# A change to a kernel

A Trainium2 kernel in raw Bass for eight cores. Each change is traced through the code before it is run; then its result is given, and at the end why.

## The inputs

From the reference program:

~~~python
kernel_name = 'mk_macaron_d1_jaxref_1024_b067bb'
def setup_inputs(seed: int = 0):
    np.random.seed(seed)
    _w = jnp.asarray
    def _L0_attn_setup():
        import jax, jax.numpy as jnp
        import numpy as np
        B, N, D, H = (2, 2048, 1024, 16)
        HD = D // H
        SCALING = (D / H) ** 0.5
        EPS = 1e-05
        key = jax.random.key(seed)
        k1, k2, k3 = jax.random.split(key, 3)
        return {'z': jax.random.normal(k1, (B, N, D), dtype=jnp.float32), 'ln_scale': jnp.ones((D,), dtype=jnp.float32), 'ln_bias': jnp.zeros((D,), dtype=jnp.float32), 'w_qkv': jax.random.normal(k2, (D, 3 * D), dtype=jnp.float32) * D ** (-0.5), 'w_proj': jax.random.normal(k3, (D, D), dtype=jnp.float32) * D ** (-0.5), 'b_proj': jnp.zeros((D,), dtype=jnp.float32)}
    _L0_attn_in = _L0_attn_setup()
    def _L0_ffn_setup():
        import jax, jax.numpy as jnp
        import numpy as np
        DIM = 1024
        HEADS = 8
        NUM_EXPERTS = 65536
        NUM_KEYS = 256
        DIM_KEY = 512
        TOPK = 16
        def _rmsnorm(v, g):
            scale = jnp.sqrt(jnp.asarray(v.shape[-1], v.dtype))
            n = jnp.maximum(jnp.linalg.norm(v, axis=-1, keepdims=True), 1e-12)
            return v / n * g * scale
        key = jax.random.key(seed)
        ks = jax.random.split(key, 6)
        B, N = (2, 512)
        x = jax.random.normal(ks[0], (B, N, DIM), dtype=jnp.float32)
        gamma = jnp.ones((DIM,), dtype=jnp.float32)
        wq = jax.random.normal(ks[1], (2 * HEADS * DIM_KEY, DIM), dtype=jnp.float32) * 0.02
        keys = jax.random.normal(ks[2], (HEADS, NUM_KEYS, 2, DIM_KEY), dtype=jnp.float32) * 0.02
        table_down = jax.random.normal(ks[3], (NUM_EXPERTS, DIM), dtype=jnp.float32) * 0.02
        table_up = jax.random.normal(ks[4], (NUM_EXPERTS, DIM), dtype=jnp.float32) * 0.02
        return {'x': x, 'gamma': gamma, 'wq': wq, 'keys': keys, 'table_down': table_down, 'table_up': table_up}
    _L0_ffn_in = _L0_ffn_setup()
    _d = {
        "L0_attn_z": _L0_attn_in["z"],
        "L0_attn_ln_scale": _L0_attn_in["ln_scale"],
        "L0_attn_ln_bias": _L0_attn_in["ln_bias"],
        "L0_attn_w_qkv": _L0_attn_in["w_qkv"],
        "L0_attn_w_proj": _L0_attn_in["w_proj"],
        "L0_attn_b_proj": _L0_attn_in["b_proj"],
        "L0_ffn_gamma": _L0_ffn_in["gamma"],
        "L0_ffn_wq": _L0_ffn_in["wq"],
        "L0_ffn_keys": _L0_ffn_in["keys"],
        "L0_ffn_table_down": _L0_ffn_in["table_down"],
        "L0_ffn_table_up": _L0_ffn_in["table_up"],
    }
    _x0 = _d["L0_attn_z"]
    _d["L0_attn_z"] = jax.random.normal(jax.random.fold_in(jax.random.key(seed), 1), (8, 2048, 1024), dtype=_x0.dtype)
    del _x0
    return _d
~~~

## The kernel

This version passes the check below. Parts that the changes do not touch are left out, as marked.

~~~python
import math
import numpy as np
import concourse.bass as bass
import concourse.mybir as mybir
from concourse.bass_utils import run_bass_kernel_spmd
from contextlib import ExitStack
F32 = mybir.dt.float32
BF16 = mybir.dt.bfloat16
U16 = mybir.dt.uint16
U32 = mybir.dt.uint32
U8 = mybir.dt.uint8
AF = mybir.ActivationFunctionType
OP = mybir.AluOpType
AX = mybir.AxisListType
P = 128
LN_EPS = 1e-5
T = 2048
NT = 16
NB = 4
# ... lines 20 to 23 left out
D = 1024
DC = 8
FH = 8
NK = 256
DK = 512
DKC = 4
PH = 16
# ... lines 31 to 39 stand in the diff
        self.n = 0
    def up(self, inst, by=1):
        inst.then_inc(self.s, by)
        self.n += by
        return self.n
def build_nc():
    nc = bass.Bass("TRN2", target_bir_lowering=False)
    z_in = nc.dram_tensor("z_in", [T, D], F32, kind="ExternalInput").ap()
    fused32 = nc.dram_tensor("fused32", [NEXP, EW], F32, kind="ExternalInput").ap()
    wqT_d = nc.dram_tensor("wqT", [D, 2 * FH * DK], F32, kind="ExternalInput").ap()
    keysT_d = nc.dram_tensor("keysT", [PH, DK, NK], F32, kind="ExternalInput").ap()
    wq_a = nc.dram_tensor("wq_a", [D, D], F32, kind="ExternalInput").ap()
    wk_a = nc.dram_tensor("wk_a", [D, D], F32, kind="ExternalInput").ap()
    wv_a = nc.dram_tensor("wv_a", [D, D], F32, kind="ExternalInput").ap()
    w_proj = nc.dram_tensor("w_proj", [D, D], F32, kind="ExternalInput").ap()
    rowv = nc.dram_tensor("rowv", [5, D], F32, kind="ExternalInput").ap()
# ... lines 56 to 61 stand in the diff
        def sb(name, shape, dt):
            return ctx.enter_context(nc.sbuf_tensor(name, shape, dt))
        def psum(name, shape, dt=F32):
# ... lines 65 to 71 stand in the diff
        bproj_b = sb("bproj_b", [P, D], F32)
        ramp16 = sb("ramp16", [P, 16], F32)
        ident = sb("ident", [P, P], BF16)
        ones1 = sb("ones1", [1, P], BF16)
# ... lines 76 to 86 stand in the diff
            esz = {BF16: 2, U16: 2, F32: 4, U32: 4, U8: 1}[dt]
            nb = int(np.prod(shape[1:])) * esz
            o = cursor[0]
            assert o + nb <= AR2B
            cursor[0] = (o + nb + 127) // 128 * 128
            v = ar2[:, o:o + nb].bitcast(dt)
            if len(shape) == 2:
                return v
            return v.rearrange("p (a z) -> p a z", a=shape[1])
        wqs = [carve([P, DC, 512], BF16) for _ in range(2)]
        keyss = [carve([P, DKC, NK], BF16) for _ in range(2)]
        xn_fm = carve([P, DC, TB], BF16)
# ... lines 99 to 105 left out
        p16 = carve([P, 16], U16)
        absel = carve([P, 32], U16)
        ohq = carve([P, 256], F32)
        usel = carve([P, 16], F32)
# ... lines 110 to 125 stand in the diff
        vP = carve([P, NT, 132], BF16)
        kaug = carve([P, T], BF16)
        qaug = carve([P, T], BF16)
        expT = carve([P, 4, 512], BF16)
        wstr = [carve([P, DC, P], BF16) for _ in range(2)]
# ... lines 131 to 137 left out
        pwb = [carve([P, DC, 512], BF16) for _ in range(2)]
        ps_tr = psum("ps_tr", [P, 1024], BF16)
        ps_q = [psum(f"ps_q{i}", [P, 512], F32) for i in range(2)]
        ps_s = [psum(f"ps_s{i}", [P, 512], F32) for i in range(2)]
# ... lines 142 to 170 stand in the diff
                for side in range(2):
                    if side == 0:
                        e.wait_ge(a_ev.s, 8 * (hp + 1))
                        if hp:
# ... lines 175 to 177 left out
                    lo = side * 64
                    a_ag.up(e.dma_start(out=qaug[0:64, :], in_=qTp[lo:lo + 64, :]), 16)
                    a_ag.up(e.dma_start(out=kaug[0:64, :], in_=kTp[lo:lo + 64, :]), 16)
# ... lines 181 to 189 left out
                        out=qaug[64:65, :], in_=negm_dram[side:side + 1, :]), 16)
                    for qb in range(NQB):
                        k = (hp * 2 + side) * NQB + qb
                        e.wait_ge(a_oe.s, k + 1)
# ... lines 194 to 209 stand in the diff
                if g >= 2:
# ... lines 211 to 217 stand in the diff
                wld[g % 2].up(e.dma_start(
                    out=keyss[g % 2][:, :, :],
                    in_=keysT_d[ph].rearrange("(a p) m -> p a m", p=P)), 16)
                rows = NEXP // CONV
                for ch in range(2 * g, min(2 * g + 2, CONV)):
                    cvt.up(e.dma_start(
                        out=fusedbf[ch * rows:(ch + 1) * rows, :],
                        in_=fused32[ch * rows:(ch + 1) * rows, :]), 16)
        def pool_gather(e, c, b):
            for t in range(b * NTB, (b + 1) * NTB):
# ... lines 228 to 247 stand in the diff
                    elif k == 1:
                        e.wait_ge(a_pw.s, 8 * hp + 4)
                    else:
# ... lines 251 to 257 left out
            for half in range(2):
                o_ld.up(e.dma_start(
                    out=pwb[half][:, :, :],
                    in_=w_proj[:, half * 512:(half + 1) * 512].rearrange("(a p) m -> p a m", p=P)), 16)
        @block.gpsimd
        def _(e):
            idl.up(e.dma_start(out=ident[:], in_=ident_in), 16)
            ones.up(e.memset(ones1[:], 1.0))
            for b in range(NB):
                pool_route(e, 0, b)
            e.wait_ge(cvt.s, 16 * CONV)
            for b in range(NB):
# ... lines 270 to 272 left out
            for b in range(NB):
                if b + 1 < NB:
                    pool_route(e, 1, b + 1)
                pool_gather(e, 1, b)
        def pe_route(e, c, b):
            for tt in range(NTB):
                t = b * NTB + tt
                k = c * NT + t
                e.wait_ge(f_xn.s, k + 1)
                if k:
                    e.wait_ge(f_fm.s, k)
                if c:
                    e.wait_ge(a_fm.s, NT)
                for cc in range(DC):
                    i = e.transpose(ps_tr[:, cc * 128:(cc + 1) * 128],
                                    xn_tok[:, t, cc * 128:(cc + 1) * 128], ident[:])
                f_tr.up(i)
            e.wait_ge(f_fm.s, (c * NB + b + 1) * NTB)
            for ph in range(PH):
                g = (c * NB + b) * PH + ph
                par = g % 2
                e.wait_ge(wld[par].s, 32 * (g // 2 + 1) + (16 * 12 if c else 0))
                for dkc in range(DKC):
                    if g * DKC + dkc >= 2:
                        e.wait_ge(f_aq.s, g * DKC + dkc - 1)
                    for kk in range(DC):
                        i = e.matmul(ps_q[dkc % 2][:, 0:TB],
                                     wqs[par][:, kk, dkc * 128:(dkc + 1) * 128],
                                     xn_fm[:, kk, :], start=(kk == 0), stop=(kk == DC - 1))
                    f_pq.up(i)
                for tt in range(NTB):
# ... lines 304 to 306 left out
                    for dkc in range(DKC):
                        if tt == 0:
                            e.wait_ge(f_aq.s, g * DKC + dkc + 1)
                        i = e.matmul(ps_s[tt % 2][:, 0:NK],
                                     qT[:, dkc, tt * 128:(tt + 1) * 128],
# ... lines 312 to 340 stand in the diff
                for which in range(2):
                    e.wait_ge(wld[par].s, 32 * NB * PH // 2 + 48 * (hp // 2) + 16 * (which + 1))
                    for tb in range(NQB):
                        k = hp * 8 + which * 4 + tb
                        if k >= 2:
                            e.wait_ge(a_ev.s, k - 1)
                        if hp and which == 0:
                            e.wait_ge(a_z.s, hp * 16)
# ... lines 349 to 355 stand in the diff
                e.wait_ge(a_ag.s, 64 * hp + 32)
                if hp:
                    e.wait_ge(a_oe.s, 8 * hp)
                for t in range(NT):
                    for tkb in range(NQB):
                        for side in range(2):
# ... lines 362 to 364 left out
                            bank = (ps_q if tkb % 2 == 0 else ps_s)[side]
                            lo = side * 64
                            i = e.matmul(bank[:], qTp[lo:lo + 64, t * 128:(t + 1) * 128],
                                         kTp[lo:lo + 64, tkb * 512:(tkb + 1) * 512],
                                         start=True, stop=True, tile_position=(lo, 0))
                            a_sc.up(i)
                e.wait_ge(wld[par].s, 32 * NB * PH // 2 + 48 * (hp // 2) + 48)
                e.wait_ge(a_mx.s, 128 * (hp + 1))
                for t in range(NT):
                    n = hp * NT + t
# ... lines 375 to 381 stand in the diff
                for side in range(2):
                    vofs = 66 * side
                    e.wait_ge(a_nr.s, 16 * (hp * 2 + side + 1))
                    e.wait_ge(a_ko.s, hp * 2 + side + 1)
                    for qb in range(NQB):
                        kq = (hp * 2 + side) * NQB + qb
                        pvps = ps_x1 if kq % 2 == 0 else ps_s[0]
                        for step in range(NT + 1):
                            if step < NT:
# ... lines 391 to 393 left out
                                i = e.matmul(
                                    ps_acc[:, (step % 2) * 512:(step % 2 + 1) * 512],
# ... lines 396 to 409 left out
                        i = e.matmul(ps_q[0][0:64, :], ones1[:, 0:64], zrowb[0:1, :],
                                     start=True, stop=True)
                        a_bz.up(i)
            for t in range(NT):
                for half in range(2):
                    if t == 0 and half == 0:
                        e.wait_ge(o_ld.s, 32)
# ... lines 417 to 440 stand in the diff
                for dkc in range(DKC):
                    e.wait_ge(f_pq.s, g * DKC + dkc + 1)
                    f_aq.up(e.activation(out=qT[:, dkc, :], in_=ps_q[dkc % 2][:, 0:TB],
                                         func=AF.Copy))
            for m in range((c * NB + b) * NTB * FH, (c * NB + b + 1) * NTB * FH):
# ... lines 446 to 478 stand in the diff
                        else:
                            a_ev.up(e.activation(out=kTp[:, tb * 512:(tb + 1) * 512],
                                                 in_=ps_q[tb % 2][:], func=AF.Copy))
                for n in range(hp * 128, (hp + 1) * 128):
                    e.wait_ge(a_s2.s, n + 1)
                    if n >= 4:
                        e.wait_ge(a_pj.s, n - 3)
                    a_ex.up(e.activation(out=expT[:, n % 4, :],
                                         in_=ps_acc[:, (n % 2) * 512:(n % 2 + 1) * 512],
# ... lines 488 to 536 stand in the diff
            oy = (FH + h) * 16
            v.up(e.tensor_tensor(
                out=grid[:], in0=sxsy[:, tt, ox:ox + 16].unsqueeze(2).to_broadcast([P, 16, 16]),
                in1=sxsy[:, tt, oy:oy + 16].unsqueeze(1).to_broadcast([P, 16, 16]), op=OP.add))
# ... lines 541 to 552 left out
            v.up(e.tensor_scalar(out=absel[:, 0:16], in0=p16[:], scalar1=4, scalar2=None,
                                 op0=OP.logical_shift_right, op1=OP.bypass))
            e.wait_ge(v.s, v.n)
            v.up(e.tensor_scalar(out=absel[:, 16:32], in0=p16[:], scalar1=15, scalar2=None,
                                 op0=OP.bitwise_and, op1=OP.bypass))
            for lo, off, dst in ((0, ox, usel), (16, oy, wsel)):
                e.wait_ge(v.s, v.n)
                v.up(e.tensor_tensor(
                    out=ohq[:],
                    in0=absel[:, lo:lo + 16].unsqueeze(2).to_broadcast([P, 16, 16]),
                    in1=ramp16[:].unsqueeze(1).to_broadcast([P, 16, 16]), op=OP.is_equal))
                e.wait_ge(v.s, v.n)
                v.up(e.tensor_tensor(
                    out=ohq[:], in0=ohq[:],
                    in1=ixiy[:, tt, off:off + 16].unsqueeze(1).to_broadcast([P, 16, 16]),
                    op=OP.mult))
                e.wait_ge(v.s, v.n)
                v.up(e.tensor_reduce(out=dst[:], in_=ohq[:].rearrange("p (a z) -> p a z", a=16),
                                     axis=AX.X, op=OP.add))
            e.wait_ge(v.s, v.n)
            v.up(e.scalar_tensor_tensor(out=eidf[:], in0=usel[:], scalar=256.0, in1=wsel[:],
                                        op0=OP.mult, op1=OP.add))
            e.wait_ge(v.s, v.n)
            v.up(e.tensor_copy(out=eid[:, t, h, :], in_=eidf[:]))
            f_nm.up(e.tensor_scalar(out=stat[:, 21:22], in0=v16[:, 0:1], scalar1=-1.0,
                                    scalar2=None, op0=OP.mult, op1=OP.bypass))
            e.wait_ge(f_ex.s, k + 1)
            v.up(e.reciprocal(out=stat[:, 23:24], in_=stat[:, 22:23]))
            e.wait_ge(v.s, v.n)
            i = e.tensor_scalar(out=wgt[:, t, h, :], in0=ew16[:], scalar1=stat[:, 23:24],
                                scalar2=None, op0=OP.mult, op1=OP.bypass)
            if h == FH - 1:
                f_rt.up(i)
                e.wait_ge(f_rt.s, c * NT + t + 1)
# ... lines 587 to 589 left out
        def dve_route(e, c, b):
            for tt in range(NTB):
                k = c * NT + b * NTB + tt
                e.wait_ge(f_tr.s, k + 1)
                f_fm.up(e.tensor_copy(out=xn_fm[:, :, tt * 128:(tt + 1) * 128],
                                      in_=ps_tr[:].rearrange("p (a z) -> p a z", a=DC)))
            for ph in range(PH):
                g = (c * NB + b) * PH + ph
# ... lines 598 to 613 left out
                    v.up(e.max_index(out=ixiy[:, tt, o1 + 8:o1 + 16],
                                     in_max=sxsy[:, tt, o1 + 8:o1 + 16], in_values=scr256[:]))
            e.wait_ge(v.s, v.n)
# ... lines 617 to 682 stand in the diff
                for t in range(NT):
                    for tkb in range(NQB):
                        for side in range(2):
                            n = (hp * NT + t) * 8 + tkb * 2 + side
                            bank = (ps_q if tkb % 2 == 0 else ps_s)[side]
# ... lines 688 to 690 left out
                            a_mx.up(e.tensor_scalar(
                                out=junkb[:, 512:1024], in0=bank[:], scalar1=1.0, scalar2=-1e30,
                                op0=OP.mult, op1=OP.max,
                                accum_out=m4[:, side * 4 + tkb:side * 4 + tkb + 1]))
                    e.wait_ge(a_mx.s, (hp * NT + t + 1) * 8)
                    for side in range(2):
                        if a_ng.n:
                            e.wait_ge(a_ng.s, a_ng.n)
                        v.up(e.tensor_reduce(out=stat[:, 24:25], in_=m4[:, side * 4:side * 4 + 4],
                                             axis=AX.X, op=OP.max))
# ... lines 701 to 703 left out
                        a_ng.up(e.tensor_scalar(out=negm2[:, side, t:t + 1], in0=stat[:, 24:25],
                                                scalar1=-1.0, scalar2=None, op0=OP.mult,
                                                op1=OP.bypass))
# ... lines 707 to 710 left out
                for t in range(NT):
                    e.wait_ge(a_pv.s, hp * NT + t + 1)
                    v.up(e.tensor_copy(out=vP[:, t, 0:64], in_=ps_q[t % 2][:, 0:64]))
                    a_ve.up(e.tensor_copy(out=vP[:, t, 66:130], in_=ps_q[t % 2][:, 64:128]))
                for side in range(2):
# ... lines 716 to 718 left out
                    for qb in range(NQB):
# ... lines 720 to 722 left out
                        v.up(e.reciprocal(out=zrowf[0:1, :], in_=pvps[64:65, :]))
# ... lines 724 to 726 left out
                        a_z.up(e.tensor_copy(out=zi_sb[0:64, :], in_=ps_q[0][0:64, :]))
                        e.wait_ge(a_z.s, 2 * kq + 2)
                        if kq:
                            e.wait_ge(a_od.s, 16 * kq)
# ... lines 731 to 760 stand in the diff
                    dve_route(e, 1, b + 1)
                dve_gather(e, 1, b)
        @block.tensor
        def _(e):
            e.wait_ge(idl.s, 16)
            for b in range(NB):
                pe_route(e, 0, b)
            for b in range(NB):
# ... lines 769 to 771 left out
            for b in range(NB):
                if b + 1 < NB:
# ... lines 774 to 776 left out
def _host_prep(inputs):
    w_qkv = np.asarray(inputs["L0_attn_w_qkv"], dtype=np.float32)
    H, HD = 16, 64
    cols = np.arange(D)
# ... lines 781 to 784 left out
    wqT = np.ascontiguousarray(np.asarray(inputs["L0_ffn_wq"], np.float32).T)
# ... lines 786 to 788 left out
    fused32 = np.ascontiguousarray(np.concatenate(
        [np.asarray(inputs["L0_ffn_table_down"], np.float32),
         np.asarray(inputs["L0_ffn_table_up"], np.float32)], axis=1))
    rowv = np.zeros((5, D), np.float32)
# ... lines 793 to 797 left out
    ident = np.eye(P, dtype=np.float32)
    w_proj = np.ascontiguousarray(np.asarray(inputs["L0_attn_w_proj"], np.float32))
    shared = dict(fused32=fused32, wqT=wqT, keysT=keysT, wq_a=wq_a, wk_a=wk_a,
                  wv_a=wv_a, w_proj=w_proj, rowv=rowv, ident_in=ident)
    return shared
def kernel(**inputs):
# ... lines 804 to 807 left out
    for cidx in range(ncore):
        m = dict(shared)
        m["z_in"] = np.ascontiguousarray(z[cidx])
# ... lines 811 to 813 left out
    out = np.stack([np.asarray(r["x_out"], np.float32) for r in res.results])
    return out
~~~

## The check

Each version is built for the chip and then run in the instruction-level simulator with its race detector on. The run must end, and the outputs must be finite and agree with the reference within bounds. A version can fail by a data race, a semaphore race, a deadlock, NaN or inf, wrong values, a read of memory that it has not written, or a refusal by the build. The simulator fills memory that was never written with NaN and refuses most reads of bytes that still belong to an earlier tile. The race detector takes semaphore waits and drains, with what follows from them, as order. Queue order serves between TensorE's matmuls and transposes, except in the row-tile case below; on another engine it does not order a compute instruction's write after an earlier compute instruction's read, whatever the distance. It also counts as data races, when nothing orders them, two engines on one PSUM bank and 32-partition quadrant, reads included; two matmuls from different row tiles of one tiling mode into one bank and quadrant; and two Pool instructions in which different Q7 cores both read or both write the same 16 partitions, the cores being counted from each operand's start partition. A wait on an engine's compute instruction covers its earlier compute instructions. Most reads of SBUF or PSUM bytes last written under another tensor's name are refused, padding included.

## Change 1, to the kernel above

~~~diff
--- before.py
+++ after.py
@@ -31,9 +31,13 @@
 NP = 8
 CONV = 64
 SLOTS = 128
-GR = 6
+GR = 12
+GG = 4
+NG = SLOTS // GG
+NJ = 5
+ND = 8
 NQB = 4
-AR2B = 75 * 1024
+AR2B = 112 * 1024
 class Sem:
     def __init__(self, nc, ctx, name):
         self.s = ctx.enter_context(nc.semaphore(name))
@@ -56,6 +60,8 @@
     ident_in = nc.dram_tensor("ident_in", [P, P], F32, kind="ExternalInput").ap()
     fusedbf = nc.dram_tensor("fusedbf", [NEXP, EW], BF16, kind="Internal").ap()
     negm_dram = nc.dram_tensor("negm_dram", [2, T], BF16, kind="Internal").ap()
+    xa_d = nc.dram_tensor("xa_d", [T, D], F32, kind="Internal").ap()
+    x2_d = nc.dram_tensor("x2_d", [T, D], F32, kind="Internal").ap()
     x_out = nc.dram_tensor("x_out", [T, D], F32, kind="ExternalOutput").ap()
     ctx = ExitStack()
     with ctx:
@@ -65,7 +71,6 @@
             return ctx.enter_context(nc.psum_tensor(name, shape, dt))
         def sem(name):
             return Sem(nc, ctx, name)
-        X = sb("X", [P, NT, D], F32)
         gamma_b = sb("gamma_b", [P, D], F32)
         lns_b = sb("lns_b", [P, D], F32)
         lnb_b = sb("lnb_b", [P, D], F32)
@@ -76,11 +81,14 @@
         eid = sb("eid", [P, NT, FH, 16], U32)
         wgt = sb("wgt", [P, NT, FH, 16], F32)
         junkb = sb("junkb", [P, 1024], BF16)
+        xt = [sb(f"xt{i}", [P, D], F32) for i in range(2)]
+        yt = [sb(f"yt{i}", [P, D], F32) for i in range(2)]
+        ztmp = sb("ztmp", [P, D], F32)
         stat = sb("stat", [P, 32], F32)
         kconst = sb("kconst", [P, 2], F32)
         ar1 = sb("ar1", [P, NT * D * 2], U8)
         xn_tok = ar1[:, :].bitcast(BF16).rearrange("p (a b) -> p a b", a=NT)
-        zn_fm = ar1[:, :].bitcast(BF16).rearrange("p (a b) -> p a b", a=DC)
+        zn_fm = ar1[:, :].bitcast(BF16).rearrange("p (a c b) -> p a c b", a=NT, c=DC)
         ar2 = sb("ar2", [P, AR2B], U8)
         cursor = [0]
         def carve(shape, dt):
@@ -110,16 +118,14 @@
         wsel = carve([P, 16], F32)
         eidf = carve([P, 16], F32)
         ew16 = carve([P, 16], F32)
-        ztmp = carve([P, D], F32)
         gbuf = carve([P, GR, EW], BF16)
+        junkg = carve([P, NJ, D], BF16)
         hbuf = carve([P, SLOTS], F32)
-        hgel = [carve([P, 1], F32) for _ in range(2)]
-        hg = carve([P, SLOTS], F32)
-        diag2 = [carve([P, P], BF16) for _ in range(2)]
+        hgel = carve([P, SLOTS], F32)
+        hg = [carve([P, SLOTS], F32) for _ in range(2)]
+        diag = carve([P, ND, P], BF16)
         cursor[0] = 0
         O_fm = carve([P, DC, T], BF16)
-        az = carve([P, D], F32)
-        aupd = carve([P, D], F32)
         attn_base = cursor[0]
         qTp = carve([P, T], BF16)
         kTp = carve([P, T], BF16)
@@ -142,29 +148,28 @@
         ps_acc = psum("ps_acc", [P, 1024], F32)
         ps_x1 = psum("ps_x1", [P, 512], F32)
         ld = sem("ld")
-        st = sem("st")
+        xl = [sem("xl0"), sem("xl1")]
+        xs = [sem("xs0"), sem("xs1")]
         idl = sem("idl")
         ones = sem("ones")
         cvt = sem("cvt")
         kc = sem("kc")
         v = sem("v")
-        f_var, f_std, f_z, f_sq, f_nrm, f_xn = [
-            sem(n) for n in ("f_var", "f_std", "f_z", "f_sq", "f_nrm", "f_xn")]
+        f_w, f_sq, f_nx, f_xn = [sem(n) for n in ("f_w", "f_sq", "f_nx", "f_xn")]
         f_tr, f_fm, f_pq, f_aq, f_ps, f_vs = [
             sem(n) for n in ("f_tr", "f_fm", "f_pq", "f_aq", "f_ps", "f_vs")]
         f_nm, f_ex, f_rt = [sem(n) for n in ("f_nm", "f_ex", "f_rt")]
         wld = [sem("wld0"), sem("wld1")]
         gt = [sem(f"gt{r}") for r in range(GR)]
-        g_dot, g_gel, g_hg, g_dg, g_up, g_acc, g_x = [
-            sem(n) for n in ("g_dot", "g_gel", "g_hg", "g_dg", "g_up", "g_acc", "g_x")]
-        a_var, a_std, a_zn, a_tr, a_fm = [
-            sem(n) for n in ("a_var", "a_std", "a_zn", "a_tr", "a_fm")]
+        g_dot, g_gel, g_hg, g_dg, g_up, g_acc = [
+            sem(n) for n in ("g_dot", "g_gel", "g_hg", "g_dg", "g_up", "g_acc")]
+        a_xa, a_zn, a_tr, a_fm = [sem(n) for n in ("a_xa", "a_zn", "a_tr", "a_fm")]
         a_pw, a_ev, a_ag, a_ko, a_sc, a_mx, a_nd, a_nr = [
             sem(n) for n in ("a_pw", "a_ev", "a_ag", "a_ko", "a_sc", "a_mx", "a_nd", "a_nr")]
         a_ng, a_pv, a_ve, a_s2, a_ex, a_pj, a_z, a_bz, a_oe, a_od = [
             sem(n) for n in ("a_ng", "a_pv", "a_ve", "a_s2", "a_ex", "a_pj", "a_z", "a_bz",
                              "a_oe", "a_od")]
-        o_ld, o_p, o_e, o_x = [sem(n) for n in ("o_ld", "o_p", "o_e", "o_x")]
+        o_ld, o_p, o_x = [sem(n) for n in ("o_ld", "o_p", "o_x")]
         block = ctx.enter_context(nc.Block())
         def sync_attn(e):
             for hp in range(NP):
@@ -194,16 +199,56 @@
                         a_od.up(e.dma_start(
                             out=O_fm[side * 64:(side + 1) * 64, hp, qb * 512:(qb + 1) * 512],
                             in_=oev[0:64, :]), 16)
+        def load_x(e, k, src, t):
+            xl[k % 2].up(e.dma_start(out=xt[k % 2][:], in_=src[t * P:(t + 1) * P, :]), 16)
+        def store_y(e, k, dst, t):
+            xs[k % 2].up(e.dma_start(out=dst[t * P:(t + 1) * P, :], in_=yt[k % 2][:]), 16)
         @block.sync
         def _(e):
-            ld.up(e.dma_start(out=X[:], in_=z_in.rearrange("(t p) d -> p t d", p=P)), 16)
             for i, buf in enumerate((gamma_b, lns_b, lnb_b, bproj_b)):
                 ld.up(e.dma_start(out=buf[:], in_=rowv[i:i + 1, :].to_broadcast([P, D])), 16)
             ld.up(e.dma_start(out=ramp16[:], in_=rowv[4:5, 0:16].to_broadcast([P, 16])), 16)
+            for t in range(NT):
+                if t >= 2:
+                    e.wait_ge(f_nx.s, t - 1)
+                load_x(e, t, z_in, t)
+            for t in range(NT):
+                e.wait_ge(f_nx.s, min(NT, NT - 1 + t))
+                if t >= 2:
+                    e.wait_ge(g_acc.s, t - 1)
+                load_x(e, NT + t, z_in, t)
+                if t:
+                    e.wait_ge(a_xa.s, t)
+                    store_y(e, t - 1, xa_d, t - 1)
+            e.wait_ge(a_xa.s, NT)
+            store_y(e, NT - 1, xa_d, NT - 1)
             sync_attn(e)
-            e.wait_ge(g_x.s, 2 * NT)
-            st.up(e.dma_start(out=x_out.rearrange("(t p) d -> p t d", p=P), in_=X[:]), 16)
-            e.wait_ge(st.s, 16)
+            e.wait_ge(xs[0].s, 16 * NT // 2)
+            e.wait_ge(xs[1].s, 16 * NT // 2)
+            for t in range(NT):
+                if t >= 2:
+                    e.wait_ge(o_x.s, 2 * (t - 1))
+                else:
+                    e.wait_ge(g_acc.s, NT - 1 + t)
+                load_x(e, 2 * NT + t, xa_d, t)
+                if t:
+                    e.wait_ge(o_x.s, 2 * t)
+                    store_y(e, NT + t - 1, x2_d, t - 1)
+            e.wait_ge(o_x.s, 2 * NT)
+            store_y(e, 2 * NT - 1, x2_d, NT - 1)
+            e.wait_ge(xs[0].s, 16 * NT)
+            e.wait_ge(xs[1].s, 16 * NT)
+            for t in range(NT):
+                if t >= 2:
+                    e.wait_ge(g_acc.s, NT + t - 1)
+                load_x(e, 3 * NT + t, x2_d, t)
+                if t:
+                    e.wait_ge(g_acc.s, NT + t)
+                    store_y(e, 2 * NT + t - 1, x_out, t - 1)
+            e.wait_ge(g_acc.s, 2 * NT)
+            store_y(e, 3 * NT - 1, x_out, NT - 1)
+            e.wait_ge(xs[0].s, 16 * NT * 3 // 2)
+            e.wait_ge(xs[1].s, 16 * NT * 3 // 2)
         def pool_route(e, c, b):
             for ph in range(PH):
                 g = (c * NB + b) * PH + ph
@@ -211,7 +256,7 @@
                     e.wait_ge(f_ps.s, NTB * (g - 1))
                 if g == NB * PH:
                     e.wait_ge(o_p.s, 2 * NT)
-                    e.wait_ge(o_x.s, NT)
+                    e.wait_ge(o_x.s, 2 * NT)
                 wld[g % 2].up(e.dma_start(
                     out=wqs[g % 2][:, :, :],
                     in_=wqT_d[:, ph * 512:(ph + 1) * 512].rearrange("(a p) m -> p a m", p=P)), 16)
@@ -228,20 +273,20 @@
                 e.wait_ge(f_rt.s, c * NT + t + 1)
                 for s in range(SLOTS):
                     n = (c * NT + t) * SLOTS + s
-                    if n >= GR:
-                        e.wait_ge(g_dot.s, n - GR + 1)
-                        e.wait_ge(g_up.s, n - GR + 1)
-                    gt[n % GR].up(e.indirect_dma_start(
+                    i = e.indirect_dma_start(
                         out=gbuf[:, n % GR, :], out_offset=None, in_=fusedbf,
                         in_offset=bass.IndirectOffsetOnAxis(
-                            ap=eid[:, t, s // 16, s % 16:s % 16 + 1], axis=0)), 16)
+                            ap=eid[:, t, s // 16, s % 16:s % 16 + 1], axis=0))
+                    if n >= GR and s % GG == 0:
+                        i._wait_ge(g_up.s, n - GR + GG)
+                    gt[n % GR].up(i, 16)
         def pool_attn(e):
             for hp in range(NP):
                 par = hp % 2
                 for k, wt in enumerate((wq_a, wk_a, wv_a)):
                     if k == 0:
                         if hp == 0:
-                            e.wait_ge(g_x.s, NT)
+                            e.wait_ge(g_acc.s, NT)
                             e.wait_ge(a_fm.s, NT)
                         else:
                             e.wait_ge(a_pj.s, 128 * hp)
@@ -312,29 +357,32 @@
                                      keyss[par][:, dkc, :],
                                      start=(dkc == 0), stop=(dkc == DKC - 1))
                     f_ps.up(i)
+        def pe_zn(e, t):
+            e.wait_ge(a_zn.s, t + 1)
+            if t:
+                e.wait_ge(a_fm.s, t)
+            for cc in range(DC):
+                i = e.transpose(ps_tr[:, cc * 128:(cc + 1) * 128],
+                                junkb[:, cc * 128:(cc + 1) * 128], ident[:])
+            a_tr.up(i)
         def pe_gather(e, c, b):
             for t in range(b * NTB, (b + 1) * NTB):
                 k = c * NT + t
                 for s in range(SLOTS):
                     n = k * SLOTS + s
-                    e.wait_ge(g_dg.s, n + 1)
                     if s == 0 and k:
                         e.wait_ge(g_acc.s, k)
+                    if c == 0 and t and s == 32:
+                        pe_zn(e, t - 1)
+                    e.wait_ge(g_dg.s, n + 1)
                     for half in range(2):
-                        i = e.matmul(ps_acc[:, half * 512:(half + 1) * 512], diag2[n % 2][:],
+                        i = e.matmul(ps_acc[:, half * 512:(half + 1) * 512], diag[:, n % ND, :],
                                      gbuf[:, n % GR, D + half * 512:D + (half + 1) * 512],
                                      start=(s == 0), stop=(s == SLOTS - 1),
                                      skip_group_check=True)
                     g_up.up(i)
         def pe_attn(e):
-            for t in range(NT):
-                e.wait_ge(a_zn.s, t + 1)
-                if t:
-                    e.wait_ge(a_fm.s, t)
-                for cc in range(DC):
-                    i = e.transpose(ps_tr[:, cc * 128:(cc + 1) * 128],
-                                    junkb[:, cc * 128:(cc + 1) * 128], ident[:])
-                a_tr.up(i)
+            pe_zn(e, NT - 1)
             e.wait_ge(a_fm.s, NT)
             for hp in range(NP):
                 par = hp % 2
@@ -349,7 +397,7 @@
                             e.wait_ge(a_ve.s, hp * NT)
                         for kk in range(DC):
                             i = e.matmul(ps_q[tb % 2][:], wstr[par][:, kk, :],
-                                         zn_fm[:, kk, tb * 512:(tb + 1) * 512],
+                                         zn_fm[:, 4 * tb:4 * tb + 4, kk, :],
                                          start=(kk == 0), stop=(kk == DC - 1))
                         a_pw.up(i)
                 e.wait_ge(a_ev.s, 8 * (hp + 1))
@@ -375,7 +423,7 @@
                     if n >= 2:
                         e.wait_ge(a_ve.s, n - 1)
                     for kk in range(DC):
-                        i = e.matmul(ps_q[t % 2][:, 0:128], zn_fm[:, kk, t * 128:(t + 1) * 128],
+                        i = e.matmul(ps_q[t % 2][:, 0:128], zn_fm[:, t, kk, :],
                                      wstr[par][:, kk, :], start=(kk == 0), stop=(kk == DC - 1))
                     a_pv.up(i)
                 e.wait_ge(a_ve.s, (hp + 1) * NT)
@@ -417,24 +465,14 @@
                         e.wait_ge(a_od.s, 64 * 16)
                         e.wait_ge(a_z.s, 128)
                     if t:
-                        e.wait_ge(o_e.s, 2 * (t - 1) + half + 1)
+                        e.wait_ge(o_x.s, 2 * (t - 1) + half + 1)
                     for kk in range(DC):
                         i = e.matmul(ps_q[half][:], O_fm[:, kk, t * 128:(t + 1) * 128],
                                      pwb[half][:, kk, :], start=(kk == 0), stop=(kk == DC - 1))
                     o_p.up(i)
-        def act_norm(e, c):
-            for t in range(NT):
-                k = c * NT + t
-                e.wait_ge(f_var.s, k + 1)
-                if k == 0:
-                    e.wait_ge(kc.s, 2)
-                f_std.up(e.activation(out=stat[:, 14:15], in_=stat[:, 13:14], func=AF.Sqrt,
-                                      bias=kconst[:, 0:1]))
-                e.wait_ge(f_z.s, k + 1)
-                f_sq.up(e.activation(out=junkb[:, 0:D], in_=ztmp[:], func=AF.Square,
-                                     accum_out=stat[:, 16:17]))
-                e.wait_ge(f_sq.s, k + 1)
-                f_nrm.up(e.activation(out=stat[:, 17:18], in_=stat[:, 16:17], func=AF.Sqrt))
+        def act_sqrt(e):
+            e.wait_ge(f_w.s, f_sq.n + 1)
+            f_sq.up(e.activation(out=stat[:, 16:18], in_=stat[:, 14:16], func=AF.Sqrt))
         def act_route(e, c, b):
             for ph in range(PH):
                 g = (c * NB + b) * PH + ph
@@ -446,33 +484,41 @@
                 e.wait_ge(f_nm.s, m + 1)
                 f_ex.up(e.activation(out=ew16[:], in_=v16[:], func=AF.Exp, bias=stat[:, 21:22],
                                      accum_out=stat[:, 22:23]))
+        def act_diag(e, n0, t):
+            for n in range(n0, n0 + GG):
+                if n >= ND:
+                    e.wait_ge(g_up.s, n - ND + 1)
+                g_dg.up(e.activation(out=diag[:, n % ND, :], in_=ident[:], func=AF.Copy,
+                                     scale=hg[t % 2][:, n % SLOTS:n % SLOTS + 1]))
+        def act_zn(e, t):
+            e.wait_ge(a_tr.s, t + 1)
+            a_fm.up(e.activation(out=zn_fm[:, t, :, :],
+                                 in_=ps_tr[:].rearrange("p (a z) -> p a z", a=DC), func=AF.Copy))
         def act_gather(e, c, b):
             for t in range(b * NTB, (b + 1) * NTB):
-                for s in range(SLOTS + 1):
-                    n = (c * NT + t) * SLOTS + s
-                    if s < SLOTS:
-                        e.wait_ge(g_dot.s, n + 1)
-                        if n >= 2:
-                            e.wait_ge(g_hg.s, n - 1)
-                        g_gel.up(e.activation(out=hgel[n % 2][:], in_=hbuf[:, s:s + 1],
-                                              func=AF.Gelu))
-                    if s >= 1:
-                        m = n - 1
-                        e.wait_ge(g_hg.s, m + 1)
-                        if m >= 2:
-                            e.wait_ge(g_up.s, m - 1)
-                        g_dg.up(e.activation(out=diag2[m % 2][:], in_=ident[:], func=AF.Copy,
-                                             scale=hg[:, s - 1:s]))
+                for j in range(NG):
+                    g = (c * NT + t) * NG + j
+                    e.wait_ge(g_dot.s, GG * (g + 1))
+                    g_gel.up(e.activation(out=hgel[:, j * GG:(j + 1) * GG],
+                                          in_=hbuf[:, j * GG:(j + 1) * GG], func=AF.Gelu))
+                    if j:
+                        e.wait_ge(g_hg.s, g)
+                        act_diag(e, GG * (g - 1), t)
+                    if c == 0 and t and j == 3:
+                        act_sqrt(e)
+                    if c == 0 and t and j == 32 // GG + 1:
+                        act_zn(e, t - 1)
+                e.wait_ge(g_hg.s, g + 1)
+                act_diag(e, GG * g, t)
         def act_attn(e):
-            for k in range(2 * NT):
-                e.wait_ge(a_var.s, k + 1)
-                a_std.up(e.activation(out=stat[:, 14:15], in_=stat[:, 13:14], func=AF.Sqrt,
-                                      bias=kconst[:, 0:1]))
+            act_sqrt(e)
+            act_zn(e, NT - 1)
             for hp in range(NP):
                 for which in range(2):
                     for tb in range(NQB):
                         e.wait_ge(a_pw.s, hp * 8 + which * 4 + tb + 1)
                         if which == 0:
+                            e.wait_ge(kc.s, 1)
                             a_ev.up(e.activation(out=qTp[:, tb * 512:(tb + 1) * 512],
                                                  in_=ps_q[tb % 2][:], func=AF.Copy,
                                                  scale=kconst[:, 1:2]))
@@ -488,49 +534,49 @@
                                          func=AF.Exp))
         @block.scalar
         def _(e):
-            act_norm(e, 0)
+            for t in range(NT):
+                act_sqrt(e)
             for b in range(NB):
                 act_route(e, 0, b)
             for b in range(NB):
                 act_gather(e, 0, b)
             act_attn(e)
-            act_norm(e, 1)
+            for t in range(NT):
+                act_sqrt(e)
             act_route(e, 1, 0)
             for b in range(NB):
                 if b + 1 < NB:
                     act_route(e, 1, b + 1)
                 act_gather(e, 1, b)
-        def dve_norm(e, c):
-            for t in range(NT):
-                k = c * NT + t
-                if c == 0 and t == 0:
-                    e.wait_ge(ld.s, 96)
-                if c:
-                    e.wait_ge(o_x.s, t + 1)
-                v.up(e.bn_stats(out=stat[:, 0:6], in_=X[:, t, 0:512]))
-                v.up(e.bn_stats(out=stat[:, 6:12], in_=X[:, t, 512:1024]))
-                e.wait_ge(v.s, v.n)
-                f_var.up(e.bn_aggr(out=stat[:, 12:14], in_=stat[:, 0:12]))
-                e.wait_ge(f_std.s, k + 1)
-                v.up(e.reciprocal(out=stat[:, 15:16], in_=stat[:, 14:15]))
-                e.wait_ge(v.s, v.n)
-                if k:
-                    e.wait_ge(f_sq.s, k)
-                f_z.up(e.tensor_scalar(out=ztmp[:], in0=X[:, t, :], scalar1=stat[:, 12:13],
-                                       scalar2=stat[:, 15:16], op0=OP.subtract, op1=OP.mult))
-                e.wait_ge(f_nrm.s, k + 1)
-                v.up(e.tensor_scalar(out=stat[:, 18:19], in0=stat[:, 17:18], scalar1=1e-12,
-                                     scalar2=None, op0=OP.max, op1=OP.bypass))
-                e.wait_ge(v.s, v.n)
-                v.up(e.reciprocal(out=stat[:, 19:20], in_=stat[:, 18:19]))
-                e.wait_ge(v.s, v.n)
-                v.up(e.tensor_scalar(out=stat[:, 20:21], in0=stat[:, 19:20],
-                                     scalar1=float(math.sqrt(D)), scalar2=None,
-                                     op0=OP.mult, op1=OP.bypass))
-                e.wait_ge(v.s, v.n)
-                f_xn.up(e.scalar_tensor_tensor(out=xn_tok[:, t, :], in0=ztmp[:],
-                                               scalar=stat[:, 20:21], in1=gamma_b[:],
-                                               op0=OP.mult, op1=OP.mult))
+        def dve_norm(e, x, t):
+            v.up(e.bn_stats(out=stat[:, 0:6], in_=x[:, 0:512]))
+            v.up(e.bn_stats(out=stat[:, 6:12], in_=x[:, 512:1024]))
+            e.wait_ge(v.s, v.n)
+            v.up(e.bn_aggr(out=stat[:, 12:14], in_=stat[:, 0:12]))
+            e.wait_ge(v.s, v.n)
+            v.up(e.tensor_scalar(out=stat[:, 14:15], in0=stat[:, 13:14], scalar1=LN_EPS,
+                                 scalar2=None, op0=OP.add, op1=OP.bypass))
+            f_w.up(e.tensor_scalar(out=stat[:, 15:16], in0=stat[:, 13:14], scalar1=float(D),
+                                   scalar2=None, op0=OP.mult, op1=OP.bypass))
+            e.wait_ge(f_sq.s, f_w.n)
+            v.up(e.reciprocal(out=stat[:, 18:19], in_=stat[:, 16:17]))
+            e.wait_ge(v.s, v.n)
+            v.up(e.tensor_scalar(out=stat[:, 19:20], in0=stat[:, 17:18],
+                                 scalar1=stat[:, 18:19], scalar2=1e-12,
+                                 op0=OP.mult, op1=OP.max))
+            e.wait_ge(v.s, v.n)
+            v.up(e.reciprocal(out=stat[:, 20:21], in_=stat[:, 19:20]))
+            e.wait_ge(v.s, v.n)
+            v.up(e.tensor_scalar(out=stat[:, 21:22], in0=stat[:, 20:21],
+                                 scalar1=stat[:, 18:19], scalar2=float(math.sqrt(D)),
+                                 op0=OP.mult, op1=OP.mult))
+            f_nx.up(e.scalar_tensor_tensor(out=ztmp[:], in0=x[:], scalar=stat[:, 12:13],
+                                           in1=gamma_b[:], op0=OP.subtract, op1=OP.mult))
+            e.wait_ge(v.s, v.n)
+            e.wait_ge(f_nx.s, f_nx.n)
+            f_xn.up(e.tensor_scalar(out=xn_tok[:, t, :], in0=ztmp[:], scalar1=stat[:, 21:22],
+                                    scalar2=None, op0=OP.mult, op1=OP.bypass))
+            e.wait_ge(f_xn.s, f_xn.n)
         def dve_select(e, c, t, tt, h):
             k = (c * NT + t) * FH + h
             ox = h * 16
@@ -617,66 +663,97 @@
             for tt in range(NTB):
                 for h in range(FH):
                     dve_select(e, c, b * NTB + tt, tt, h)
+        def dve_acc(e, c, t):
+            k = c * NT + t
+            q = NT + t if c == 0 else 3 * NT + t
+            dst = ztmp if c == 0 else yt[k % 2]
+            e.wait_ge(g_up.s, (k + 1) * SLOTS)
+            e.wait_ge(xl[q % 2].s, 16 * (q // 2 + 1))
+            if c:
+                e.wait_ge(xs[k % 2].s, 16 * ((NT + k) // 2))
+            g_acc.up(e.scalar_tensor_tensor(out=dst[:], in0=ps_acc[:], scalar=0.5,
+                                            in1=xt[q % 2][:], op0=OP.mult, op1=OP.add))
+        def dve_ln_stats(e, t):
+            e.wait_ge(g_acc.s, t + 1)
+            v.up(e.bn_stats(out=stat[:, 0:6], in_=ztmp[:, 0:512]))
+            v.up(e.bn_stats(out=stat[:, 6:12], in_=ztmp[:, 512:1024]))
+            e.wait_ge(v.s, v.n)
+            v.up(e.bn_aggr(out=stat[:, 12:14], in_=stat[:, 0:12]))
+            e.wait_ge(v.s, v.n)
+            v.up(e.tensor_scalar(out=stat[:, 14:15], in0=stat[:, 13:14], scalar1=LN_EPS,
+                                 scalar2=None, op0=OP.add, op1=OP.bypass))
+            f_w.up(e.tensor_scalar(out=stat[:, 15:16], in0=stat[:, 13:14],
+                                   scalar1=1.0 + LN_EPS, scalar2=LN_EPS * LN_EPS,
+                                   op0=OP.mult, op1=OP.add))
+        def dve_ln_scale(e):
+            e.wait_ge(f_sq.s, f_w.n)
+            v.up(e.reciprocal(out=stat[:, 18:20], in_=stat[:, 16:18]))
+            e.wait_ge(v.s, v.n)
+            v.up(e.tensor_scalar(out=stat[:, 20:21], in0=stat[:, 18:19],
+                                 scalar1=stat[:, 12:13], scalar2=-1.0,
+                                 op0=OP.mult, op1=OP.mult))
+            v.up(e.tensor_scalar(out=stat[:, 21:22], in0=stat[:, 18:19], scalar1=1.0,
+                                 scalar2=None, op0=OP.add, op1=OP.bypass))
+        def dve_ln_res(e, t):
+            dve_ln_scale(e)
+            e.wait_ge(v.s, v.n)
+            if t >= 2:
+                e.wait_ge(xs[t % 2].s, 16 * (t // 2))
+            v.up(e.tensor_scalar(out=yt[t % 2][:], in0=ztmp[:], scalar1=stat[:, 21:22],
+                                 scalar2=stat[:, 20:21], op0=OP.mult, op1=OP.add))
+            e.wait_ge(v.s, v.n)
+            a_xa.up(e.tensor_tensor(out=yt[t % 2][:], in0=yt[t % 2][:], in1=bproj_b[:],
+                                    op=OP.add))
+        def dve_ln_zn(e, t):
+            v.up(e.scalar_tensor_tensor(out=ztmp[:], in0=ztmp[:], scalar=stat[:, 12:13],
+                                        in1=lns_b[:], op0=OP.subtract, op1=OP.mult))
+            e.wait_ge(v.s, v.n)
+            if t:
+                e.wait_ge(a_tr.s, t)
+            a_zn.up(e.scalar_tensor_tensor(out=junkb[:], in0=ztmp[:], scalar=stat[:, 19:20],
+                                           in1=lnb_b[:], op0=OP.mult, op1=OP.add))
+            e.wait_ge(a_zn.s, t + 1)
+        def dve_hg(e, g, t):
+            j = g % NG
+            i = e.tensor_tensor(
+                out=hg[t % 2][:, j * GG:(j + 1) * GG], in0=hgel[:, j * GG:(j + 1) * GG],
+                in1=wgt[:, t, j * GG // 16, j * GG % 16:j * GG % 16 + GG], op=OP.mult)
+            i._wait_ge(g_gel.s, g + 1)
+            g_hg.up(i)
         def dve_gather(e, c, b):
             for t in range(b * NTB, (b + 1) * NTB):
                 k = c * NT + t
-                wflat = wgt[:, t, :, :].rearrange("p a z -> p (a z)")
-                for s in range(SLOTS + 1):
+                e.wait_ge(f_xn.s, k + 1)
+                e.wait_ge(f_rt.s, k + 1)
+                for s in range(SLOTS):
                     n = k * SLOTS + s
-                    if s < SLOTS:
-                        e.wait_ge(gt[n % GR].s, 16 * (n // GR + 1))
-                        if s == 0:
-                            e.wait_ge(f_xn.s, k + 1)
-                            e.wait_ge(f_rt.s, k + 1)
-                        if n:
-                            e.wait_ge(g_dot.s, n)
-                        g_dot.up(e.scalar_tensor_tensor(
-                            out=junkb[:, 0:D], in0=gbuf[:, n % GR, 0:D], scalar=1.0,
-                            in1=xn_tok[:, t, :], op0=OP.mult, op1=OP.mult,
-                            accum_out=hbuf[:, s:s + 1]))
-                    if s >= 1:
-                        e.wait_ge(g_gel.s, n)
-                        g_hg.up(e.tensor_tensor(out=hg[:, s - 1:s], in0=hgel[(n - 1) % 2][:],
-                                                in1=wflat[:, s - 1:s], op=OP.mult))
-                e.wait_ge(g_up.s, (k + 1) * SLOTS)
-                g_acc.up(e.scalar_tensor_tensor(out=ztmp[:], in0=ps_acc[:], scalar=0.5,
-                                                in1=X[:, t, :], op0=OP.mult, op1=OP.add))
-                e.wait_ge(g_acc.s, k + 1)
-                g_x.up(e.tensor_copy(out=X[:, t, :], in_=ztmp[:]))
+                    if s % GG == 0 and n >= NJ:
+                        e.wait_ge(g_dot.s, n - NJ + GG)
+                    i = e.scalar_tensor_tensor(
+                        out=junkg[:, n % NJ, :], in0=gbuf[:, n % GR, 0:D], scalar=1.0,
+                        in1=xn_tok[:, t, :], op0=OP.mult, op1=OP.mult,
+                        accum_out=hbuf[:, s:s + 1])
+                    i._wait_ge(gt[n % GR].s, 16 * (n // GR + 1))
+                    g_dot.up(i)
+                    if s and s % GG == 0:
+                        dve_hg(e, n // GG - 1, t)
+                    if t and s == 7:
+                        dve_acc(e, c, t - 1)
+                    if c == 0 and t:
+                        if s == 11:
+                            dve_ln_stats(e, t - 1)
+                        elif s == 15:
+                            dve_ln_res(e, t - 1)
+                        elif s == 21:
+                            dve_ln_zn(e, t - 1)
+                dve_hg(e, n // GG, t)
+            if b == NB - 1:
+                dve_acc(e, c, NT - 1)
+                if c == 0:
+                    dve_ln_stats(e, NT - 1)
+                    dve_ln_res(e, NT - 1)
+                    dve_ln_zn(e, NT - 1)
         def dve_attn(e):
-            for t in range(NT):
-                e.wait_ge(g_x.s, NT)
-                v.up(e.bn_stats(out=stat[:, 0:6], in_=X[:, t, 0:512]))
-                v.up(e.bn_stats(out=stat[:, 6:12], in_=X[:, t, 512:1024]))
-                e.wait_ge(v.s, v.n)
-                a_var.up(e.bn_aggr(out=stat[:, 12:14], in_=stat[:, 0:12]))
-                e.wait_ge(a_std.s, 2 * t + 1)
-                v.up(e.reciprocal(out=stat[:, 15:16], in_=stat[:, 14:15]))
-                e.wait_ge(v.s, v.n)
-                v.up(e.tensor_scalar(out=az[:], in0=X[:, t, :], scalar1=stat[:, 12:13],
-                                     scalar2=stat[:, 15:16], op0=OP.subtract, op1=OP.mult))
-                e.wait_ge(v.s, v.n)
-                v.up(e.tensor_tensor(out=aupd[:], in0=X[:, t, :], in1=az[:], op=OP.add))
-                e.wait_ge(v.s, v.n)
-                v.up(e.tensor_copy(out=X[:, t, :], in_=aupd[:]))
-                v.up(e.bn_stats(out=stat[:, 0:6], in_=az[:, 0:512]))
-                v.up(e.bn_stats(out=stat[:, 6:12], in_=az[:, 512:1024]))
-                e.wait_ge(v.s, v.n)
-                a_var.up(e.bn_aggr(out=stat[:, 12:14], in_=stat[:, 0:12]))
-                e.wait_ge(a_std.s, 2 * t + 2)
-                v.up(e.reciprocal(out=stat[:, 15:16], in_=stat[:, 14:15]))
-                e.wait_ge(v.s, v.n)
-                v.up(e.tensor_scalar(out=aupd[:], in0=az[:], scalar1=stat[:, 12:13],
-                                     scalar2=stat[:, 15:16], op0=OP.subtract, op1=OP.mult))
-                e.wait_ge(v.s, v.n)
-                v.up(e.tensor_tensor(out=aupd[:], in0=aupd[:], in1=lns_b[:], op=OP.mult))
-                e.wait_ge(v.s, v.n)
-                if t:
-                    e.wait_ge(a_tr.s, t)
-                a_zn.up(e.tensor_tensor(out=junkb[:, 0:D], in0=aupd[:], in1=lnb_b[:], op=OP.add))
-                e.wait_ge(a_tr.s, t + 1)
-                a_fm.up(e.tensor_copy(out=zn_fm[:, :, t * 128:(t + 1) * 128],
-                                      in_=ps_tr[:].rearrange("p (a z) -> p a z", a=DC)))
             for hp in range(NP):
                 e.wait_ge(a_ag.s, 64 * hp + 32)
                 a_ko.up(e.memset(kaug[64:65, :], 1.0))
@@ -731,30 +808,28 @@
                         a_oe.up(e.tensor_tensor(out=oev[0:64, :], in0=pvps[0:64, :],
                                                 in1=zi_sb[0:64, :], op=OP.mult))
             for t in range(NT):
+                q = 2 * NT + t
+                e.wait_ge(xl[q % 2].s, 16 * (q // 2 + 1))
+                e.wait_ge(xs[t % 2].s, 16 * ((NT + t) // 2))
                 for half in range(2):
                     lo = half * 512
                     e.wait_ge(o_p.s, 2 * t + half + 1)
-                    if t and half == 0:
-                        e.wait_ge(o_x.s, t)
-                    o_e.up(e.scalar_tensor_tensor(
-                        out=aupd[:, lo:lo + 512], in0=ps_q[half][:], scalar=1.0,
-                        in1=bproj_b[:, lo:lo + 512], op0=OP.mult, op1=OP.add))
-                    e.wait_ge(o_e.s, 2 * t + half + 1)
-                    v.up(e.tensor_tensor(out=az[:, lo:lo + 512], in0=aupd[:, lo:lo + 512],
-                                         in1=X[:, t, lo:lo + 512], op=OP.add))
-                e.wait_ge(v.s, v.n)
-                o_x.up(e.tensor_copy(out=X[:, t, :], in_=az[:]))
+                    o_x.up(e.tensor_tensor(out=yt[t % 2][:, lo:lo + 512], in0=ps_q[half][:],
+                                           in1=xt[q % 2][:, lo:lo + 512], op=OP.add))
+                e.wait_ge(o_x.s, 2 * (t + 1))
+                dve_norm(e, yt[t % 2], t)
         @block.vector
         def _(e):
-            kc.up(e.memset(kconst[:, 0:1], LN_EPS))
             kc.up(e.memset(kconst[:, 1:2], 0.125))
-            dve_norm(e, 0)
+            e.wait_ge(ld.s, 80)
+            for t in range(NT):
+                e.wait_ge(xl[t % 2].s, 16 * (t // 2 + 1))
+                dve_norm(e, xt[t % 2], t)
             for b in range(NB):
                 dve_route(e, 0, b)
             for b in range(NB):
                 dve_gather(e, 0, b)
             dve_attn(e)
-            dve_norm(e, 1)
             dve_route(e, 1, 0)
             for b in range(NB):
                 if b + 1 < NB:
~~~

### Trace

1. Hunks in order:
- Constants: GR 6→12; new GG=4, NG=32, NJ=5, ND=8; AR2B 75→112 KiB.
- DRAM `xa_d`, `x2_d`; resident `X` removed; `xt`, `yt` (two each) and `ztmp` added.
- `zn_fm` is laid out per tile over `ar1`.
- Arena: `junkg`, `hgel`, two `hg`, eight `diag`; `az`, `aupd` dropped.
- Semaphores: `xl`, `xs`, `f_w`, `f_nx`, `a_xa` and others; `st`, `g_x`, `o_e` and others removed.
- Sync: tile loads and stores in four phases. Pool: one wait per four gathers.
- PE: `pe_zn` inside the gather, new `zn_fm` slices. ACT: `act_sqrt`, grouped Gelu and diag, `act_zn`.
- DVE: algebraic norms, deferred accumulation and LN, `yt` output.

2. SBUF bytes per partition: four [P,D] rows 16384; `ramp16`, `ident`, `ones1` 576; `eid`, `wgt` 16384; `junkb` 2048; `xt`, `yt` 16384; `ztmp` 4096; `stat`, `kconst` 136; `ar1` 32768; `ar2` 114688. The sum is 203464. The Trainium skill gives about 208 KiB usable, so about 9,400 remain.

3. Arena. The old gather part was 24576 + 4096 + 512 + 256 + 512 + 512 = 30464, so the unseen rest was at most 76800 − 30464 = 46336. The new part is 49152 + 10240 + 512 + 512 + 1024 + 2048 = 63488. The total is at most 109824 of 114688, and `assert o + nb <= AR2B` holds.

4. Is a `gbuf` slot refilled too early? `i._wait_ge(g_up.s, n - GR + GG)` acts at s%4==0. At n=12 it needs g_up≥4, and gathers 12..15 refill slots 0..3, used by matmuls 0..3. At n=2048 it needs 2040; the oldest user of the last slot is 2039. Each matmul follows its diag, hg, Gelu and dot through waits, so the dot's read of the slot is covered too.

5. `junkg` has five slots, and the guard reads `n >= NJ`. At n=4 no wait is emitted, yet dots 5, 6, 7 reuse slots 0, 1, 2. Is that unordered? After dot 4, `dve_hg(e, 0, t)` waits for g_gel≥1, and that Gelu waited for `g_dot.s, GG * (g + 1)` = 4. Dots 5..7 stand behind that wait. At n=8 the wait is 7; dot 11 takes slot 1, last used by 6. At n=128 it is 127; dot 131 follows 126. Ordered.

6. Small buffers. `hbuf` column s is rewritten one tile later, after the closing `dve_hg` waited for that tile's last Gelu. `hgel` is rewritten after ACT's closing `g_hg` wait. `hg[t % 2]` is rewritten behind a wait on a Gelu that follows all earlier diags on ACT; a wait on a compute instruction covers the engine's earlier compute instructions. Diag 8 waits for g_up≥1 and diag 4095 for 4088, exactly the prior matmul of the slot.

7. Could the deferred work deadlock? In tile t≥1, DVE reaches `dve_acc` after dot 7. It needs all matmuls of tile t−1; their last diags are issued at the end of ACT's previous tile. Gathers 4..7 need only g_up≥base−4. PE's s=0 matmul waits for that g_acc, and gathers 12..15 need base+4, which follows. `dve_ln_stats` at s=11 raises f_w; ACT's `act_sqrt` at j=3 needs dots 12..15; dot 15 precedes `dve_ln_res`. `dve_ln_zn` at s=21 precedes PE's `pe_zn` at s=32. `act_zn` at j=9 has already emitted diags 0..35, so PE can reach its transposes. No cycle appears, and the tail tile follows the same order through `act_attn` and `pe_attn`.

8. `act_zn(u)` overwrites `xn_tok[:, u]` through `zn_fm`. It runs in tile u+1, after ACT waited for that tile's dots, so tile u's dots are done. PE's older transposes are covered by a_tr. Both names are views of `ar1`. `ps_tr` is a bank of its own; `pe_zn` waits for the previous a_fm, and the later route waits for a_fm NT. `junkb` is rewritten only after `a_tr.s, t`.

9. `xt` traffic. Loads 0..15: load 2 waits f_nx≥1, load 15 waits 14. Load 16 waits 15 and load 17 waits 16, so the readers 14 and 15 are finished. Loads 18..31 wait for g_acc. Load 32 waits for g_acc 15, load 33 for 16, then o_x 2(t−1). Loads 48 and 49 follow o_x 32. In every case the consumer waited for the earlier load on that parity, so two loads never share a semaphore in flight. DVE's targets match: q=16 needs 144, q=63 needs 512.

10. `yt` traffic. `dve_ln_res(2)` needs xs[0]≥16, store 0. The output phase at t=0, 1 needs 128, eight stores per parity; t=2 needs 144. The second accumulation at t=0 needs 256, at t=15 `(32+15)//2` = 23, 368. The final waits are 384 = 24 stores. Reads of `xa_d` and `x2_d` come after complete waits of 128 and 256.

11. Shared `stat` columns. `f_sq.n + 1` on ACT and `f_w.n` on DVE pair 16 norms, 16 LNs and 16 norms in the same order. DVE rewrites 14:16 only after f_sq; ACT rewrites 16:18 only after a later f_w. Column 21 is also the route's bias, but norms and LN never overlap a route in that interval, and DVE waits for f_ex. `ztmp` is guarded by the waits on f_xn, v and a_zn.

12. Values. The first norm is (x−m)·r/max(√(D·var)·r,1e-12)·γ·√D; columns 18 to 21 give that. The residual is x(1+r)−m·r plus the projection bias. The second LN's factor is 1/√(var(1+ε)+ε²), since (var+ε)(var/(var+ε)+ε) expands to it. `0.5` and the residual source agree in both passes.

13. Operands. `zn_fm[:, 4*tb:4*tb+4, kk, :]` gives 4×128=512 moving columns in token order for a [P,512] bank; the partition is dim 0. `zn_fm[:, t, kk, :]` is 128 wide. `wgt` slices are [P,4] within one head, since 16 is a multiple of 4. Hidden arithmetic checks of `_wait_ge` are not printed, and nothing visible forbids it.

14. Arena reuse at the attention edge: Pool now waits g_acc NT and a_fm NT before writing `wstr`, covering dots, matmuls and transposes. On return, `o_p` and `o_x` 2·NT guard the weights; o_x now counts two per tile, 32 in all. PE's `ps_q[half]` waits for o_x 2(t−1)+half+1, the tile that read it. `kc` is raised once and awaited at 1; `ld` reaches 80 from five loads.

15. No fault was found. The riskiest access is the reuse of `junkg` at dots 5..7, where the guard is skipped; `i._wait_ge(g_gel.s, g + 1)` closes it. The 3-D moving operand and left-out lines leave some doubt. The forecast is a pass.

Verdict before the run: it passes the check (chance of passing: 83 in 100).

### Result

The version passed the check. It also gave the right result on a Trainium2 chip.

## Why change 1 passed

A near version failed with a data race:

~~~text
RaceCondition: Single-core race (core 0)
WRITE(ar2) without proper synchronization with prior op READ(ar2) which is PE instruction #12123, but this WRITE is only synchronized with PE instructions through #12112.
Prior Instruction I-71478 :  PE Matmult out=[dt.float32@ps_q1_set:[[512, 128], [1, 512]]] in=[dt.bfloat16@ar2_set+21504:[[59392, 128], [1, 512]], dt.bfloat16@ar2_set+4224:[[59392, 128], [1, 128]]] start_tensor_calc=False stop_tensor_calc=False tile_size=(128, 128) tile_position=(0, 0) 
[cut]
~~~

From that version to this one:

~~~diff
--- before.py
+++ after.py
@@ -38,5 +38,5 @@
 ND = 8
 NQB = 4
-AR2B = 116 * 1024
+AR2B = 112 * 1024
 class Sem:
     def __init__(self, nc, ctx, name):
@@ -84,4 +84,5 @@
         xt = [sb(f"xt{i}", [P, D], F32) for i in range(2)]
         yt = [sb(f"yt{i}", [P, D], F32) for i in range(2)]
+        ztmp = sb("ztmp", [P, D], F32)
         stat = sb("stat", [P, 32], F32)
         kconst = sb("kconst", [P, 2], F32)
@@ -118,5 +119,4 @@
         eidf = carve([P, 16], F32)
         ew16 = carve([P, 16], F32)
-        ztmp = carve([P, D], F32)
         gbuf = carve([P, GR, EW], BF16)
         junkg = carve([P, NJ, D], BF16)
~~~

The most breakable place is `dve_norm(e, yt[t % 2], t)`, now called inside the output-projection loop. It writes `ztmp` while TensorE still has tiles to project. `ztmp = sb("ztmp", [P, D], F32)` keeps that scratch out of `ar2`.

The near version had `ztmp = carve([P, D], F32)`. Its message fits the projection. In bf16 elements, `O_fm` starts at 0, so 4224 = 2·2048 + 128 is tile 1, kk 2. `pwb[1]` starts at 16384 + 4096 = 20480, so 21504 is `pwb[1][:, 2, :]`, bytes 43008 to 44031. Instruction #12123 is the third matmul of tile 1, half 1. Counting back, #12112 ends tile 0, half 1, which is the group DVE awaits with `e.wait_ge(o_p.s, 2 * t + half + 1)` at value 2.

The unnamed write is therefore tile 0's `f_nx` write of `ztmp`: between DVE's waits for `o_p` 2 and 3, nothing else that DVE, or an engine released by it, writes lies in `ar2`. Its exact offset rests on left-out carves. `pwb[1]` is read through tile 15, so the overlap would also corrupt weights (not run).

The kernel before carved `ztmp` too, but `dve_norm(e, 1)` came after `dve_attn`, whose loop had awaited `o_p` 32. The overlap in bytes and the missing order come from the message; that both views are carved from `ar2` comes from the code.

The trace in hindsight. The forecast was right, but no step reached the place that decides the case. Step 11 closes `ztmp` by "the waits on f_xn, v and a_zn", which order its own users. Step 14 reviews arena reuse without asking where `ztmp` lies while `dve_norm` runs beside the projection. Step 2 does count it as a separate 4096 bytes.

Recounted: 203464 and about 9,400, 109824, the `junkg` waits 7 and 127, and the `xs` values 128, 144, 256, 368, 384.

Step 3's bound rests on left-out carves, made safe by the old assert. The result settles step 13's doubt about `_wait_ge` and step 15's about the 3-D moving operand, the latter on the chip as well.

To carry over. When a change moves a computation into a loop where another engine still reads a shared arena, check where each scratch buffer it writes lies against the views live in that phase, and whether its waits cover all their remaining readers.
